# A change to a kernel

A Trainium2 kernel in Tile. Each change is traced through the code before it is run; then its result is given, and at the end why.

## The inputs

From the reference program:

~~~python
kernel_name = 'mk_gnn_resnorm_d2_gnn_r8_4a3870'
~~~

The reference program's inputs, by name, type and shape:

~~~text
x: float32 [12500, 64]
src: int32 [200000]
dst: int32 [200000]
edge_attr_32: float32 [200000, 32]
edge_type_8: int32 [200000]
L0_gnn_u: float32 [16, 32]
L0_gnn_W1: float32 [192, 64]
L0_gnn_b1: float32 [64]
L0_gnn_W2: float32 [160, 64]
L0_gnn_b2: float32 [64]
L1_gnn_fc_weight: float32 [8, 64, 64]
L1_gnn_attn_weight: float32 [8, 128, 1]
~~~

## The kernel

This version passes the check below.

~~~python
from contextlib import ExitStack
import concourse.bass as bass
import concourse.tile as tile
from concourse import mybir
from concourse._compat import with_exitstack
from concourse.bass import ds
from concourse.masks import make_identity
F32 = mybir.dt.float32
BF16 = mybir.dt.bfloat16
I32 = mybir.dt.int32
AF = mybir.ActivationFunctionType
OP = mybir.AluOpType
AX = mybir.AxisListType
ENG = mybir.EngineType
PSUM = bass.MemoryType.PSUM
N, E, D, DE, NR = 12500, 200000, 64, 32, 8
P = 125
EC = 128
NT = N // P
KS = 4
RE = KS * EC
S = 2
K = S * KS
RQ = 4
NCE = -(-E // EC)
NRE = -(-NCE // KS)
NRUN = -(-NRE // RQ) * RQ
NC = NRUN * KS
NG = -(-NRE // S)
W = 96
NWIN = (N + W - 1) // W
LATE = 1
NS = NG + LATE
NQ1 = 4
Q = 3 * NR + 1
C = D + 1
EPS = 1e-5
@with_exitstack
def gnn_kernel(ctx: ExitStack, tc, x, xT, src, dstp, dst, et, eaT, u, W1, b1, W2, b2, fc, aw, out):
    nc = tc.nc
    consts = ctx.enter_context(tc.tile_pool(name="consts", bufs=1))
    keep = ctx.enter_context(tc.tile_pool(name="keep", bufs=1))
    dram = ctx.enter_context(tc.tile_pool(name="dram", bufs=1, space=bass.MemoryType.DRAM))
    fixed = ctx.enter_context(tc.tile_pool(name="fixed", bufs=1, space=PSUM))
    a_tab = dram.tile([N + W, D], F32, name="a_tab")
    b_tab = dram.tile([N, D], F32, name="b_tab")
    z_tab = dram.tile([N * NR, D + 1], F32, name="z_tab")
    d_tab = dram.tile([N + W, Q], BF16, name="d_tab")
    x1_tab = dram.tile([N, D], F32, name="x1_tab")
    bases = dram.tile([3, NRUN], F32, name="bases")
    rel_tab = dram.tile([NRUN, RE], BF16, name="rel_tab")
    ident = consts.tile([128, 128], F32, name="ident")
    make_identity(nc, ident)
    none = consts.tile([P, 1], F32, name="none")
    nc.vector.memset(none, 0.0)
    eps = consts.tile([P, 1], F32, name="eps")
    nc.vector.memset(eps, EPS)
    iota = consts.tile([128, 128], F32, name="iota")
    nc.gpsimd.iota(iota, pattern=[[1, 128]], base=0, channel_multiplier=0,
                   allow_small_or_imprecise_dtypes=True)
    iota_p = consts.tile([128, 1], F32, name="iota_p")
    nc.gpsimd.iota(iota_p, pattern=[[0, 1]], base=0, channel_multiplier=1,
                   allow_small_or_imprecise_dtypes=True)
    minus_p = consts.tile([128, 1], F32, name="minus_p")
    nc.vector.tensor_scalar_mul(minus_p, iota_p, -1.0)
    steps = consts.tile([128, NWIN], F32, name="steps")
    nc.gpsimd.iota(steps, pattern=[[W, NWIN]], base=0, channel_multiplier=0,
                   allow_small_or_imprecise_dtypes=True)
    firsts = consts.tile([P, NT], F32, name="firsts")
    nc.gpsimd.iota(firsts, pattern=[[P, NT]], base=0, channel_multiplier=0,
                   allow_small_or_imprecise_dtypes=True)
    paces = consts.tile([1, NS], F32, name="paces")
    nc.gpsimd.iota(paces, pattern=[[P, NS]], base=0, channel_multiplier=0,
                   allow_small_or_imprecise_dtypes=True)
    ones_row = consts.tile([1, W], BF16, name="ones_row")
    nc.vector.memset(ones_row, 1.0)
    psc = fixed.tile([128, 512], F32, name="psc")
    nc.vector.tensor_copy(psc[:, :128], iota)
    iota_n, iota_r = psc[:EC, :W], psc[:EC, :NR]
    w1x = consts.tile([D, 2, D], F32, name="w1x")
    nc.sync.dma_start(w1x, W1[0:2 * D, :].rearrange("(s i) o -> i s o", s=2))
    w1u = consts.tile([DE, D], F32, name="w1u")
    nc.sync.dma_start(w1u, W1[2 * D + DE:, :])
    w2x = consts.tile([2 * D, D], F32, name="w2x")
    nc.sync.dma_start(w2x, W2[0:2 * D, :])
    w2u = consts.tile([DE, D], F32, name="w2u")
    nc.sync.dma_start(w2u, W2[2 * D:, :])
    u0 = consts.tile([DE, 1], F32, name="u0")
    nc.sync.dma_start(u0, u[0:1, :].rearrange("o c -> c o"))
    c1 = consts.tile([P, D], F32, name="c1")
    nc.sync.dma_start(c1, b1.partition_broadcast(P))
    c2 = consts.tile([P, D], F32, name="c2")
    nc.sync.dma_start(c2, b2.partition_broadcast(P))
    fcw = consts.tile([D, NR, D], F32, name="fcw")
    nc.scalar.dma_start(fcw, fc.rearrange("r i o -> i r o"))
    wsd = consts.tile([D, 2, NR], F32, name="wsd")
    src_i = keep.tile([EC, NC], I32, name="src_i")
    nc.scalar.dma_start(src_i, src)
    et_i = keep.tile([EC, NC], I32, name="et_i")
    nc.scalar.dma_start(et_i, et)
    dst_i = keep.tile([EC, NC], I32, name="dst_i")
    nc.scalar.dma_start(dst_i, dstp)
    rel = keep.tile([EC, NC], F32, name="rel")
    base_b = keep.tile([EC, NRUN], F32, name="base_b")
    row_i = keep.tile([EC, NC], I32, name="row_i")
    nc.vector.scalar_tensor_tensor(row_i, src_i, float(NR), et_i, OP.mult, OP.add)
    base_row = keep.tile([1, NRUN], I32, name="base_row")
    count_row = keep.tile([1, NRUN], I32, name="count_row")
    runs_more = keep.tile([1, 1], I32, name="runs_more")
    slot_row = keep.tile([1, NS + 1], I32, name="slot_row")
    dqs = []
    for j in range(2):
        t = keep.tile([P, Q], BF16, name=f"dq{j}")
        nc.vector.memset(t[:, 3 * NR:], 1.0)
        dqs.append(t)
    nodes = ctx.enter_context(ExitStack())
    npool = nodes.enter_context(tc.tile_pool(name="nodes", bufs=1))
    xa = npool.tile([2 * D, N + W], F32, name="xa")
    nc.gpsimd.memset(xa[D:, :], 0.0)
    for j in range(4):
        s = slice(j * (N // 4), (j + 1) * (N // 4))
        nc.sync.dma_start(xa[:D, s], xT[:, s])
    aws = []
    for j in range(4):
        t = npool.tile([128, S, D], F32, name=f"aw{j}")
        for s in range(S):
            nc.scalar.dma_start(t[W:, s, :], W1[2 * D:2 * D + DE, :])
        aws.append(t)
    with (
        tc.tile_pool(name="pre", bufs=1) as pre,
        tc.tile_pool(name="pre2", bufs=2) as pre2,
        tc.tile_pool(name="pre_ps", bufs=2, space=PSUM) as pps,
    ):
        for c, wu in ((c1, w1u), (c2, w2u)):
            ps = pps.tile([P, 4, 2 * D], F32, tag="ab", name="ps_c")
            nc.tensor.matmul(ps[:, 0, :D], u0.to_broadcast([DE, P]), wu, start=True, stop=True)
            nc.vector.tensor_add(c, c, ps[:, 0, :D])
        for j in range(NT // 4):
            ps = pps.tile([P, 4, 2 * D], F32, tag="ab", name="ps_ab")
            for i in range(4):
                t = j * 4 + i
                nc.tensor.matmul(ps[:, i, :], xa[:D, t * P:(t + 1) * P], w1x, start=True, stop=True)
            a_s = pre2.tile([P, 4, D], F32, name="a_s", bufs=4)
            b_s = pre2.tile([P, 4, D], F32, name="b_s", bufs=4)
            nc.scalar.copy(b_s, ps[:, :, D:])
            nc.vector.tensor_add(a_s, ps[:, :, :D], c1[:, None, :].to_broadcast([P, 4, D]))
            rows = slice(j * 4 * P, (j + 1) * 4 * P)
            nc.sync.dma_start(b_tab[rows, :].rearrange("(i p) d -> p i d", p=P), b_s)
            nc.scalar.dma_start(a_tab[rows, :].rearrange("(i p) d -> p i d", p=P), a_s)
        zero = pre.tile([W, D], F32, name="zero")
        nc.vector.memset(zero, 0.0)
        nc.scalar.dma_start(a_tab[N:, :], zero)
        zero_q = pre.tile([W, Q], BF16, name="zero_q")
        nc.vector.memset(zero_q, 0.0)
        nc.scalar.dma_start(d_tab[N:, :], zero_q)
        NQ = NRUN // RQ
        dg = pre.tile([NQ, RQ, RE], I32, name="dg")
        nc.sync.dma_start(dg, dst.rearrange("(q r) e -> q r e", r=RQ))
        low = pre.tile([NQ, RQ], F32, name="low")
        nc.vector.tensor_reduce(low, dg, AX.X, OP.min)
        nc.sync.dma_start(bases[0].rearrange("(q r) -> q r", r=RQ), low)
        dr = pre.tile([NQ, RQ, RE], BF16, name="dr")
        nc.vector.tensor_sub(dr, dg, low.unsqueeze(2).to_broadcast([NQ, RQ, RE]))
        nc.sync.dma_start(rel_tab.rearrange("(q r) e -> q r e", r=RQ), dr)
        high = pre.tile([NQ, RQ], F32, name="high")
        nc.vector.tensor_reduce(high, dg, AX.X, OP.max)
        nc.vector.tensor_sub(high, high, low)
        past = pre.tile([NQ, RQ, NWIN], F32, name="past")
        nc.vector.tensor_tensor(past, steps[:NQ, None, :].to_broadcast([NQ, RQ, NWIN]),
                                high.unsqueeze(2).to_broadcast([NQ, RQ, NWIN]), OP.is_le)
        count = pre.tile([NQ, RQ], F32, name="count")
        nc.vector.tensor_reduce(count, past, AX.X, OP.add)
        nc.sync.dma_start(bases[1].rearrange("(q r) -> q r", r=RQ), count)
        begun = pre.tile([NQ, RQ, NT], F32, name="begun")
        nc.vector.tensor_tensor(begun, firsts[:NQ, None, :].to_broadcast([NQ, RQ, NT]),
                                low.unsqueeze(2).to_broadcast([NQ, RQ, NT]), OP.is_le)
        at = pre.tile([NQ, RQ], F32, name="at")
        nc.vector.tensor_reduce(at, begun, AX.X, OP.add)
        nc.vector.tensor_scalar(at, at, -1.0, float(P), OP.add, OP.mult)
        nc.sync.dma_start(bases[2].rearrange("(q r) -> q r", r=RQ), at)
        both = pre.tile([1, 3, NRUN], F32, name="both")
        nc.sync.dma_start(both, bases.rearrange("(o s) r -> o s r", o=1))
        nc.vector.tensor_copy(base_row, both[:, 0, :])
        nc.vector.tensor_copy(count_row, both[:, 1, :])
        more = pre.tile([1, 1], F32, name="more")
        nc.vector.tensor_reduce(more, both[:, 1, :], AX.X, OP.max)
        one = pre.tile([1, 1], F32, name="one")
        nc.vector.tensor_scalar(one, more, 1.5, None, OP.is_lt)
        nc.vector.tensor_scalar(more, more, 1.5, float(NRUN), OP.is_ge, OP.mult)
        nc.vector.tensor_copy(runs_more, more)
        lo = [pre.tile([1, 2 * NS], F32, name=f"lo{i}") for i in range(2)]
        for t in lo:
            nc.vector.memset(t, float(N))
        nc.vector.tensor_reduce(lo[0][:, :NG - 1], both[:, 2, S:].rearrange("o (g s) -> o g s", s=S), AX.X, OP.min)
        step = 1
        while step < NS:
            nc.vector.tensor_tensor(lo[1][:, :NS], lo[0][:, :NS], lo[0][:, step:step + NS], OP.min)
            lo.reverse()
            step *= 2
        up = [pre.tile([1, 2 * NS], F32, name=f"up{i}") for i in range(2)]
        for t in up:
            nc.vector.memset(t, float(P))
        nc.vector.scalar_tensor_tensor(up[0][:, NS:], lo[0][:, :NS], one, paces, OP.mult, OP.subtract)
        step = 1
        while step < NS:
            nc.vector.tensor_tensor(up[1][:, NS:], up[0][:, NS:], up[0][:, NS - step:2 * NS - step], OP.min)
            up.reverse()
            step *= 2
        done = pre.tile([1, NS], F32, name="done")
        nc.vector.scalar_tensor_tensor(done, up[0][:, NS:], float(P), paces, OP.min, OP.add)
        nc.vector.tensor_copy(slot_row[:, NS:], done[:, NS - 1:])
        nc.vector.tensor_scalar(slot_row[:, :NS], done, -float(P), 0.0, OP.add, OP.max)
        nc.sync.dma_start(base_b, bases[0].partition_broadcast(EC))
        nc.vector.tensor_sub(
            rel.rearrange("p (r k) -> p r k", k=KS), dst_i.rearrange("p (r k) -> p r k", k=KS),
            base_b.unsqueeze(2).to_broadcast([EC, NRUN, KS]))
        for s in range(2):
            awb = pre2.tile([D, NR, D], F32, name="awb")
            nc.scalar.dma_start(awb, aw[:, s * D:(s + 1) * D].partition_broadcast(D))
            nc.vector.tensor_mul(awb, awb, fcw)
            nc.vector.tensor_reduce(wsd[:, s, :], awb, AX.X, OP.add)
    def window_of(row, at, *engines):
        return nc.values_load(row[0:1, at], engines=engines, min_val=0, max_val=N - 1,
                              skip_runtime_bounds_check_because="a destination, so a node")
    def each_window(body):
        last = nc.values_load(runs_more[0:1, 0:1], min_val=0, max_val=NRUN)
        with tc.For_i(0, last) as r:
            n = nc.values_load(count_row[0:1, ds(r, 1)], min_val=1, max_val=NWIN)
            with tc.For_i(1, n) as w:
                body(r, w)
    def spread(psum, row, n):
        ps = psum.tile([W, n, 512], F32, name="ps_row")
        for s in range(n):
            nc.tensor.matmul(ps[:, s, :RE], ones_row, row[:, s, :], start=True, stop=True)
        return ps[:, :, :RE]
    def choose(work, rel_of, n):
        oh = work.tile([EC, n * KS, W], F32, name="oh")
        nc.vector.tensor_tensor(oh, iota_n[:, None, :].to_broadcast([EC, n * KS, W]),
                                rel_of.unsqueeze(2).to_broadcast([EC, n * KS, W]), OP.is_equal)
        return oh
    def gather(to, table, idx, chunks):
        for k in range(chunks):
            nc.gpsimd.indirect_dma_start(
                out=to[:, k, :], out_offset=None, in_=table[:, :],
                in_offset=bass.IndirectOffsetOnAxis(ap=idx[:, k:k + 1], axis=0))
        if chunks < to.shape[1]:
            nc.gpsimd.memset(to[:, chunks:, :], 0.0)
    def further(work, r, w):
        chunks = ds(r * KS, KS)
        idx = work.tile([EC, KS], I32, name="x_idx")
        nc.vector.tensor_copy(idx, src_i[:, chunks])
        rl = work.tile([EC, KS], F32, name="x_rel")
        nc.vector.tensor_scalar(rl, dst_i[:, chunks], base_b[:, ds(r, 1)], None, OP.subtract)
        nc.vector.tensor_scalar(rl, rl, steps[:, ds(w, 1)], None, OP.subtract)
        row_i = work.tile([1, RE], I32, name="x_row_i")
        nc.sync.dma_start(row_i, dst[ds(r, 1), :])
        nc.vector.tensor_scalar(row_i, row_i, base_b[0:1, ds(r, 1)], None, OP.subtract)
        row = work.tile([1, 1, RE], BF16, name="x_row")
        nc.vector.tensor_scalar(row[:, 0, :], row_i, steps[0:1, ds(w, 1)], None, OP.subtract)
        base = nc.s_assert_within(
            window_of(base_row, ds(r, 1), ENG.DVE, ENG.SP) + w * W, 0, N - 1,
            skip_runtime_bounds_check_because="the window holds a destination of the run")
        return idx, rl, row, base
    def sum0(work, psum, n, chunks, idx, rel_of, row_of, ea_of, wins_of, aw_t):
        row = row_of()
        cb = work.tile([128, n, RE], F32, name="cb", bufs=4)
        nc.sync.dma_start(cb[W:, :, :], ea_of.rearrange("r c e -> c r e"))
        for s, b in enumerate(wins_of(ENG.SP)):
            nc.sync.dma_start(aw_t[:W, s, :], a_tab[ds(b, W), :])
        bg = work.tile([EC, n * KS, D], F32, name="bg", bufs=4)
        gather(bg, b_tab, idx, chunks)
        yield
        ps_row = spread(psum, row, n)
        yield
        nc.vector.tensor_scalar(cb[:W, :, :], ps_row, iota_p[:W], None, OP.is_equal)
        yield
        pm = psum.tile([EC, n * KS, D], F32, name="pm")
        for k in range(n * KS):
            s, i = divmod(k, KS)
            nc.tensor.matmul(pm[:, k, :], cb[:, s, i * EC:(i + 1) * EC], aw_t[:, s, :], start=True, stop=True)
        oh = choose(work, rel_of, n)
        yield
        msg = work.tile([EC, n * KS, D], F32, name="msg")
        nc.vector.tensor_add(msg, pm, bg)
        nc.scalar.activation(msg, msg, AF.Relu)
        yield
        pa = psum.tile([128, n, W], F32, name="pa")
        for k in range(n * KS):
            s, i = divmod(k, KS)
            nc.tensor.matmul(pa[D:, s, :], msg[:, k, :], oh[:, k, :], start=(i == 0), stop=(i == KS - 1))
        yield
        wins = wins_of(ENG.DVE)
        yield
        for s, b in enumerate(wins):
            mine = xa[D:, ds(b, W)]
            nc.vector.tensor_add(mine, mine, pa[D:, s, :])
    def parts(work, v, to, shape):
        rest = work.tile(shape, F32, name="rest")
        nc.vector.tensor_copy(to(0), v)
        nc.vector.tensor_sub(rest, v, to(0))
        nc.vector.tensor_copy(to(1), rest)
        nc.vector.tensor_sub(to(2), rest, to(1))
    def finish0(work, psum, n0_of, dq):
        n0 = n0_of(ENG.DVE)
        yield
        xs = work.tile([2 * D, P], F32, name="xs")
        nc.vector.tensor_copy(xs, xa[:, ds(n0, P)])
        n0 = n0_of(ENG.SP)
        xn = work.tile([P, D], F32, name="xn")
        nc.sync.dma_start(xn, x[ds(n0, P), :])
        yield
        po = psum.tile([P, D], F32, name="po")
        nc.tensor.matmul(po, xs, w2x, start=True, stop=True)
        yield
        y = work.tile([P, D], F32, name="y")
        nc.vector.tensor_add(y, po, c2)
        nc.vector.scalar_tensor_tensor(y, y, 0.0, xn, OP.max, OP.add)
        st = work.tile([P, nc.vector.BN_STATS_DIM], F32, name="ln_st")
        nc.vector.bn_stats(out=st, in_=y)
        mv = work.tile([P, nc.vector.BN_AGGR_DIM], F32, name="ln_mv")
        nc.vector.bn_aggr(out=mv, in_=st)
        v = work.tile([P, 1], F32, name="ln_v1")
        nc.scalar.activation(v, mv[:, 1:2], AF.Sqrt, bias=eps)
        yield
        nc.vector.reciprocal(v, v)
        x1 = work.tile([P, D], F32, name="x1")
        nc.vector.tensor_scalar(x1, y, mv[:, 0:1], v, OP.subtract, OP.mult)
        nc.sync.dma_start(x1_tab[ds(n0, P), :], x1)
        yield
        px = psum.tile([D, P], F32, name="px")
        nc.tensor.transpose(px, x1, ident[:P, :P])
        yield
        x1T = work.tile([D, P], F32, name="x1T")
        nc.vector.tensor_copy(x1T, px)
        yield
        pz = psum.tile([P, NR, D], F32, name="pz")
        nc.tensor.matmul(pz, x1T, fcw, start=True, stop=True)
        yield
        pw = psum.tile([P, D], F32, name="pw")
        nc.tensor.matmul(pw[:, :2 * NR], x1T, wsd.rearrange("d s r -> d (s r)"), start=True, stop=True)
        yield
        z = work.tile([P, NR, D + 1], F32, name="z")
        nc.scalar.copy(z[:, :, :D], pz)
        nc.vector.tensor_copy(z[:, :, D], pw[:, :NR])
        nc.sync.dma_start(
            z_tab[ds(n0 * NR, P * NR), :].rearrange("(p r) c -> p (r c)", r=NR),
            z.rearrange("p r c -> p (r c)"))
        parts(work, pw[:, NR:2 * NR], lambda i: dq[:, i * NR:(i + 1) * NR], [P, NR])
        nc.sync.dma_start(d_tab[ds(n0, P), :], dq)
    def slot(i):
        return lambda engine: nc.values_load(
            slot_row[0:1, i:i + 1], engines=[engine], min_val=0, max_val=N - P,
            skip_runtime_bounds_check_because="the first node of a tile")
    def span(g):
        n = min(S, NRE - g * S)
        return n, min(n * KS, NCE - g * K), slice(g * K, g * K + n * KS)
    def row_load(work, g):
        def load():
            n = span(g)[0]
            row = work.tile([1, n, RE], BF16, name="row", bufs=4)
            nc.sync.dma_start(row, rel_tab[g * S:g * S + n, :].rearrange("(o s) e -> o s e", o=1))
            return row
        return load
    def wins_load(g):
        return lambda engine: [window_of(base_row, slice(g * S + s, g * S + s + 1), engine) for s in range(span(g)[0])]
    def all_of(pieces):
        for _ in pieces:
            pass
    class Banks:
        def __init__(self, pool, tags={}, **bufs):
            self.pool, self.tags, self.bufs = pool, tags, bufs
        def tile(self, shape, dt, name):
            return self.pool.tile(shape, dt, name=name, tag=self.tags.get(name, name), bufs=self.bufs.get(name, 1))
    groups, slots = {}, {}
    def group(g):
        if 0 <= g < NG:
            next(groups[g], None)
    def node(i):
        if 0 <= i < NS:
            next(slots[i], None)
    with (
        tc.tile_pool(name="l0", bufs=2) as work,
        tc.tile_pool(name="l0_ps", bufs=1, space=PSUM) as pool,
        tc.manual_schedule(),
    ):
        psum = Banks(pool, {"po": "small", "pw": "small"})
        for i in range(-3, NS + 2):
            g = i + 3
            if g < NG:
                n, chunks, c = span(g)
                groups[g] = sum0(work, psum, n, chunks, src_i[:, c], rel[:, c], row_load(work, g),
                                 eaT[g * S:g * S + n], wins_load(g), aws[g % 4])
            if 0 <= i < NS:
                slots[i] = finish0(work, psum, slot(i), dqs[i % 2])
            group(i + 3)
            node(i - 2)
            group(i)
            node(i - 1)
            node(i - 2)
            group(i)
            group(i + 2)
            group(i)
            node(i)
            node(i - 1)
            node(i - 2)
            node(i - 1)
            group(i)
            node(i)
            node(i - 1)
            group(i + 3)
            group(i + 1)
            node(i)
    with (
        tc.tile_pool(name="r0", bufs=1) as work,
        tc.tile_pool(name="r0_ps", bufs=1, space=PSUM) as psum,
    ):
        def more0(r, w):
            idx, rl, row, base = further(work, r, w)
            all_of(sum0(work, psum, 1, KS, idx, rl, lambda: row, eaT[ds(r, 1)], lambda engine: [base], aws[0]))
        each_window(more0)
    with (
        tc.tile_pool(name="r0n", bufs=1) as work,
        tc.tile_pool(name="r0n_ps", bufs=1, space=PSUM) as psum,
    ):
        begin = nc.values_load(slot_row[0:1, NS:], min_val=0, max_val=N)
        with tc.For_i(begin, N, P) as n0:
            at = nc.s_assert_within(n0, 0, N - P, skip_runtime_bounds_check_because="the first node of a tile")
            all_of(finish0(work, psum, lambda engine: at, dqs[0]))
    nodes.close()
    late = ctx.enter_context(tc.tile_pool(name="late", bufs=1))
    acc = late.tile([C, N + W], F32, name="acc")
    top = late.tile([C, N + W], F32, name="top")
    for t in (acc, top):
        nc.scalar.copy(t, none[:D + 1].to_broadcast([C, N + W]))
    def sum1(work, psum, n, chunks, idx, rel_of, et_of, row_of, wins_of):
        row = row_of()
        dw = work.tile([W, n, Q], BF16, name="dw", bufs=4)
        for s, b in enumerate(wins_of(ENG.SP)):
            nc.sync.dma_start(dw[:, s, :], d_tab[ds(b, W), :])
        zg = work.tile([EC, n * KS, C], F32, name="zg", bufs=4)
        gather(zg, z_tab, idx, chunks)
        yield
        off = work.tile([W, n, RE], BF16, name="off")
        for s in range(S):
            if s < n:
                ps_row = psum.tile([W, 512], F32, name="ps_row")
                nc.tensor.matmul(ps_row[:, :RE], ones_row, row[:, s, :], start=True, stop=True)
                nc.scalar.activation(off[:, s, :], ps_row[:, :RE], AF.Abs, bias=minus_p[:W])
            yield
        ohT = work.tile([W, n, RE], BF16, name="ohT", bufs=3)
        nc.scalar.activation(ohT, off, AF.Relu, bias=1.0, scale=-1.0)
        yield
        oh = choose(work, rel_of, n)
        yield
        pq = psum.tile([EC, n * KS, Q + 4], F32, name="pq")
        for k in range(n * KS):
            s, i = divmod(k, KS)
            nc.tensor.matmul(pq[:, k, :Q], ohT[:, s, i * EC:(i + 1) * EC], dw[:, s, :], start=True, stop=True)
        yield
        er = work.tile([EC, n * KS, NR], F32, name="er")
        nc.vector.tensor_tensor(er, iota_r[:, None, :].to_broadcast([EC, n * KS, NR]),
                                et_of.unsqueeze(2).to_broadcast([EC, n * KS, NR]), OP.is_equal)
        ed = work.tile([EC, n * KS, 3, NR], F32, name="ed")
        nc.vector.tensor_tensor(ed, pq[:, :, :3 * NR].rearrange("p k (j r) -> p k j r", j=3),
                                er.unsqueeze(2).to_broadcast([EC, n * KS, 3, NR]), OP.mult)
        e = work.tile([EC, n * KS], F32, name="e")
        nc.vector.tensor_reduce(e, ed.rearrange("p k j r -> p k (j r)"), AX.X, OP.add)
        yield
        nc.vector.tensor_add(e, e, zg[:, :, D])
        nc.vector.scalar_tensor_tensor(e, e, 0.0, pq[:, :, 3 * NR], OP.max, OP.mult)
        pt = psum.tile([128, n * (W + EC)], F32, name="pt")
        tp = pt[:EC, :n * W].rearrange("p (s w) -> p s w", s=n)
        tt = pt[:W, n * W:].rearrange("p (s e) -> p s e", s=n)
        t = work.tile([EC, n, W], F32, name="t")
        for i in range(KS):
            for s in range(n):
                k = s * KS + i
                to = t if i == KS - 1 else tp
                if i == 0:
                    nc.vector.tensor_scalar(to[:, s, :], oh[:, k, :], e[:, k:k + 1], None, OP.mult)
                else:
                    nc.vector.scalar_tensor_tensor(to[:, s, :], oh[:, k, :], e[:, k:k + 1], tp[:, s, :],
                                                   OP.mult, OP.max)
        for s in range(n):
            nc.tensor.transpose(tt[:, s, :], t[:, s, :], ident[:EC, :EC])
        yield
        m = work.tile([W, n], F32, name="m")
        nc.vector.tensor_reduce(m, tt, AX.X, OP.max)
        mq = work.tile([W, n, 3], BF16, name="mq")
        parts(work, m, lambda i: mq[:, :, i], [W, n])
        yield
        for k in range(n * KS):
            s, i = divmod(k, KS)
            nc.tensor.matmul(pq[:, k, Q:Q + 3], ohT[:, s, i * EC:(i + 1) * EC], mq[:, s, :], start=True, stop=True)
        yield
        em = work.tile([EC, n * KS], F32, name="em")
        nc.vector.tensor_reduce(em, pq[:, :, Q:Q + 3], AX.X, OP.add)
        nc.vector.tensor_sub(e, e, em)
        wz = work.tile([EC, n * KS, C], F32, name="wz")
        nc.scalar.activation(pq[:, :, Q + 3], e, AF.Exp)
        nc.scalar.activation(wz[:, :, D], e, AF.Exp)
        yield
        nc.vector.tensor_mul(wz[:, :, :D], zg[:, :, :D], pq[:, :, Q + 3:].to_broadcast([EC, n * KS, D]))
        yield
        pb = psum.tile([C, n, 512], F32, name="pb")[:, :, :4 * W].rearrange("c s (j w) -> c s j w", j=4)
        ph = pb[:, :, 3, :]
        for s in range(n):
            nc.tensor.matmul(pb[:, s, 0, :], m[:, s:s + 1].to_broadcast([W, C]), ident[:W, :W],
                             start=True, stop=True)
        for k in range(n * KS):
            s, i = divmod(k, KS)
            nc.tensor.matmul(ph[:, s, :], wz[:, k, :], oh[:, k, :], start=(i == 0), stop=(i == KS - 1))
        yield
        wins = wins_of(ENG.DVE)
        yield
        d = work.tile([C, n, W], F32, name="d")
        for s, b in enumerate(wins):
            most = top[:, ds(b, W)]
            nc.vector.tensor_sub(d[:, s, :], most, pb[:, s, 0, :])
            nc.vector.tensor_max(most, most, pb[:, s, 0, :])
        r = work.tile([C, 2, n, W], F32, name="r")
        fe = work.tile([C, n, W], F32, name="fe")
        nc.scalar.activation(r[:, 0, :, :], d, AF.Relu)
        nc.scalar.activation(fe, r[:, 0, :, :], AF.Exp, scale=-1.0)
        nc.scalar.activation(r[:, 1, :, :], d, AF.Relu, scale=-1.0)
        nc.scalar.activation(pb[:, :, 1, :], r[:, 1, :, :], AF.Exp, scale=-1.0)
        yield
        for s, b in enumerate(wins):
            mine = acc[:, ds(b, W)]
            nc.vector.tensor_mul(pb[:, s, 2, :], ph[:, s, :], fe[:, s, :])
            nc.vector.tensor_mul(mine, mine, pb[:, s, 1, :])
            nc.vector.tensor_add(mine, mine, pb[:, s, 2, :])
    def finish1(work, psum, n0_of, y, mv):
        n0 = n0_of(ENG.DVE)
        yield
        own = work.tile([C, P], F32, name="own")
        nc.vector.tensor_copy(own, acc[:, ds(n0, P)])
        n0 = n0_of(ENG.SP)
        xn = work.tile([P, D], F32, name="xn1")
        nc.sync.dma_start(xn, x1_tab[ds(n0, P), :])
        yield
        pl = psum.tile([P, C], F32, name="pl")
        nc.tensor.transpose(pl, own, ident[:C, :C])
        yield
        den = work.tile([P, 1], F32, name="den")
        nc.vector.tensor_scalar_max(den, pl[:, D:], 1e-30)
        nc.vector.reciprocal(den, den)
        nc.vector.scalar_tensor_tensor(y, pl[:, :D], den, xn, OP.mult, OP.add)
        st = work.tile([P, nc.vector.BN_STATS_DIM], F32, name="ln_st")
        nc.vector.bn_stats(out=st, in_=y)
        nc.vector.bn_aggr(out=mv, in_=st)
    def scale1(work, n0s_of, y, mv):
        n = len(n0s_of)
        v = work.tile([P, n], F32, name="ln_v")
        nc.scalar.activation(v, mv[:, :n, 1], AF.Sqrt, bias=eps)
        again = work.tile([1, 1], F32, name="again")
        nc.scalar.activation(again, none[:1], AF.Exp)
        nc.vector.reciprocal(v, v)
        for j, n0_of in enumerate(n0s_of):
            nc.vector.tensor_scalar(y[:, j, :], y[:, j, :], mv[:, j, 0:1], v[:, j:j + 1], OP.subtract, OP.mult)
            nc.sync.dma_start(out[ds(n0_of(ENG.SP), P), :], y[:, j, :])
    with (
        tc.tile_pool(name="l1", bufs=2) as work,
        tc.tile_pool(name="l1_ps", bufs=1, space=PSUM) as pool,
        tc.manual_schedule(),
    ):
        psum = Banks(pool, pq=2)
        groups, slots, ys = {}, {}, {}
        for i in range(-3, NS + 2):
            g = i + 3
            if g < NG:
                n, chunks, c = span(g)
                groups[g] = sum1(work, psum, n, chunks, row_i[:, c], rel[:, c], et_i[:, c],
                                 row_load(work, g), wins_load(g))
            j = i - 1
            if 0 <= j < NS:
                if j % NQ1 == 0:
                    ys[j // NQ1] = (work.tile([P, NQ1, D], F32, name="y1"),
                                    work.tile([P, NQ1, nc.vector.BN_AGGR_DIM], F32, name="ln_mv"))
                y, mv = ys[j // NQ1]
                slots[j] = finish1(work, psum, slot(j), y[:, j % NQ1, :], mv[:, j % NQ1, :])
            group(i + 3)
            group(i + 2)
            group(i)
            group(i + 2)
            group(i + 2)
            group(i + 1)
            group(i - 1)
            node(i - 1)
            group(i)
            group(i)
            group(i + 1)
            group(i - 1)
            group(i)
            node(i - 2)
            group(i - 1)
            node(i - 1)
            group(i)
            group(i)
            group(i + 1)
            node(i - 1)
            j = i - 2
            if 0 <= j < NS and (j % NQ1 == NQ1 - 1 or j == NS - 1):
                scale1(work, [slot(q) for q in range(j - j % NQ1, j + 1)], *ys[j // NQ1])
    with (
        tc.tile_pool(name="r1", bufs=1) as work,
        tc.tile_pool(name="r1_ps", bufs=1, space=PSUM) as psum,
    ):
        def more1(r, w):
            idx, rl, row, base = further(work, r, w)
            chunks = ds(r * KS, KS)
            etx = work.tile([EC, KS], I32, name="x_et")
            nc.vector.tensor_copy(etx, et_i[:, chunks])
            nc.vector.tensor_copy(idx, row_i[:, chunks])
            all_of(sum1(work, psum, 1, KS, idx, rl, etx, lambda: row, lambda engine: [base]))
        each_window(more1)
    with (
        tc.tile_pool(name="r1n", bufs=1) as work,
        tc.tile_pool(name="r1n_ps", bufs=1, space=PSUM) as psum,
    ):
        begin = nc.values_load(slot_row[0:1, NS:], min_val=0, max_val=N)
        with tc.For_i(begin, N, P) as n0:
            at = nc.s_assert_within(n0, 0, N - P, skip_runtime_bounds_check_because="the first node of a tile")
            y = work.tile([P, 1, D], F32, name="y1")
            mv = work.tile([P, 1, nc.vector.BN_AGGR_DIM], F32, name="ln_mv")
            all_of(finish1(work, psum, lambda engine: at, y[:, 0, :], mv[:, 0, :]))
            scale1(work, [lambda engine: at], y, mv)
def kernel(x, src, dst, edge_attr_32, edge_type_8, L0_gnn_u, L0_gnn_W1, L0_gnn_b1, L0_gnn_W2,
           L0_gnn_b2, L1_gnn_fc_weight, L1_gnn_attn_weight):
    import numpy as np
    import concourse.bacc as bacc
    from concourse.bass_utils import run_bass_kernel_spmd
    x, src, dst, ea, et = (np.asarray(a) for a in (x, src, dst, edge_attr_32, edge_type_8))
    more = NC * EC - E
    srcp, etp, dstp, dstr = (np.pad(a, (0, more), mode="edge") for a in (src, et, dst, dst))
    dstp[E:] = 1 << 20
    by_chunk = [a.reshape(NC, EC).T for a in (srcp, dstp, etp)]
    eap = np.pad(ea, ((0, more), (0, 0)))
    given = {
        "x": x,
        "xT": x.T,
        "src": by_chunk[0],
        "dstp": by_chunk[1],
        "dst": dstr.reshape(NRUN, RE),
        "et": by_chunk[2],
        "eaT": eap.reshape(NRUN, RE, DE).transpose(0, 2, 1),
        "u": L0_gnn_u,
        "W1": L0_gnn_W1,
        "b1": L0_gnn_b1,
        "W2": L0_gnn_W2,
        "b2": L0_gnn_b2,
        "fc": L1_gnn_fc_weight,
        "aw": np.asarray(L1_gnn_attn_weight)[:, :, 0],
    }
    nc = bacc.Bacc("TRN2", target_bir_lowering=False, num_devices=1)
    arrays, args = {}, []
    for name, a in given.items():
        a = np.ascontiguousarray(a)
        arrays[f"in_{name}"] = a
        args.append(nc.dram_tensor(f"in_{name}", a.shape, mybir.dt.from_np(a.dtype), kind="ExternalInput").ap())
    args.append(nc.dram_tensor("out", (N, D), F32, kind="ExternalOutput").ap())
    with tile.TileContext(nc) as tc:
        gnn_kernel(tc, *args)
    r = run_bass_kernel_spmd(nc, [arrays], core_ids=[0])
    return r.results[0]["out"]
~~~

## The check

Each version is built for the chip and then run in the instruction-level simulator with its race detector on. The run must end, and the outputs must be finite and agree with the reference within bounds. A version can fail by a data race, a semaphore race, a deadlock, NaN or inf, wrong values, a read of memory that it has not written, or a refusal by the build. The simulator fills memory that was never written with NaN and refuses most reads of bytes that still belong to an earlier tile. Tile gives a tile its slot at its first write; tiles of one tag take their slots in the order in which the code first writes them, while other ready work may be reordered; a deadlock over slots is found when the kernel is built.

## Change 1, to the kernel above

~~~diff
--- before.py
+++ after.py
@@ -29,8 +29,10 @@
 NG = -(-NRE // S)
 W = 96
 NWIN = (N + W - 1) // W
+FIRST = 90
 LATE = 1
 NS = NG + LATE
+NSL = NS - FIRST
 NQ1 = 4
 Q = 3 * NR + 1
 C = D + 1
@@ -69,9 +71,11 @@
     firsts = consts.tile([P, NT], F32, name="firsts")
     nc.gpsimd.iota(firsts, pattern=[[P, NT]], base=0, channel_multiplier=0,
                    allow_small_or_imprecise_dtypes=True)
-    paces = consts.tile([1, NS], F32, name="paces")
-    nc.gpsimd.iota(paces, pattern=[[P, NS]], base=0, channel_multiplier=0,
+    paces = consts.tile([1, NSL], F32, name="paces")
+    nc.gpsimd.iota(paces, pattern=[[P, NSL]], base=0, channel_multiplier=0,
                    allow_small_or_imprecise_dtypes=True)
+    one_f = consts.tile([1, 1], F32, name="one_f")
+    nc.vector.memset(one_f, 1.0)
     ones_row = consts.tile([1, W], BF16, name="ones_row")
     nc.vector.memset(ones_row, 1.0)
     psc = fixed.tile([128, 512], F32, name="psc")
@@ -107,7 +111,7 @@
     base_row = keep.tile([1, NRUN], I32, name="base_row")
     count_row = keep.tile([1, NRUN], I32, name="count_row")
     runs_more = keep.tile([1, 1], I32, name="runs_more")
-    slot_row = keep.tile([1, NS + 1], I32, name="slot_row")
+    slot_row = keep.tile([1, NSL + 1], I32, name="slot_row")
     dqs = []
     for j in range(2):
         t = keep.tile([P, Q], BF16, name=f"dq{j}")
@@ -197,19 +201,19 @@
             nc.vector.tensor_tensor(lo[1][:, :NS], lo[0][:, :NS], lo[0][:, step:step + NS], OP.min)
             lo.reverse()
             step *= 2
-        up = [pre.tile([1, 2 * NS], F32, name=f"up{i}") for i in range(2)]
+        up = [pre.tile([1, 2 * NSL], F32, name=f"up{i}") for i in range(2)]
         for t in up:
             nc.vector.memset(t, float(P))
-        nc.vector.scalar_tensor_tensor(up[0][:, NS:], lo[0][:, :NS], one, paces, OP.mult, OP.subtract)
+        nc.vector.scalar_tensor_tensor(up[0][:, NSL:], lo[0][:, FIRST:NS], one, paces, OP.mult, OP.subtract)
         step = 1
-        while step < NS:
-            nc.vector.tensor_tensor(up[1][:, NS:], up[0][:, NS:], up[0][:, NS - step:2 * NS - step], OP.min)
+        while step < NSL:
+            nc.vector.tensor_tensor(up[1][:, NSL:], up[0][:, NSL:], up[0][:, NSL - step:2 * NSL - step], OP.min)
             up.reverse()
             step *= 2
-        done = pre.tile([1, NS], F32, name="done")
-        nc.vector.scalar_tensor_tensor(done, up[0][:, NS:], float(P), paces, OP.min, OP.add)
-        nc.vector.tensor_copy(slot_row[:, NS:], done[:, NS - 1:])
-        nc.vector.tensor_scalar(slot_row[:, :NS], done, -float(P), 0.0, OP.add, OP.max)
+        done = pre.tile([1, NSL], F32, name="done")
+        nc.vector.scalar_tensor_tensor(done, up[0][:, NSL:], float(P), paces, OP.min, OP.add)
+        nc.vector.tensor_copy(slot_row[:, NSL:], done[:, NSL - 1:])
+        nc.vector.tensor_scalar(slot_row[:, :NSL], done, -float(P), 0.0, OP.add, OP.max)
         nc.sync.dma_start(base_b, bases[0].partition_broadcast(EC))
         nc.vector.tensor_sub(
             rel.rearrange("p (r k) -> p r k", k=KS), dst_i.rearrange("p (r k) -> p r k", k=KS),
@@ -233,8 +237,8 @@
         for s in range(n):
             nc.tensor.matmul(ps[:, s, :RE], ones_row, row[:, s, :], start=True, stop=True)
         return ps[:, :, :RE]
-    def choose(work, rel_of, n):
-        oh = work.tile([EC, n * KS, W], F32, name="oh")
+    def choose(work, rel_of, n, bufs=2):
+        oh = work.tile([EC, n * KS, W], F32, name="oh", bufs=bufs)
         nc.vector.tensor_tensor(oh, iota_n[:, None, :].to_broadcast([EC, n * KS, W]),
                                 rel_of.unsqueeze(2).to_broadcast([EC, n * KS, W]), OP.is_equal)
         return oh
@@ -258,7 +262,7 @@
         row = work.tile([1, 1, RE], BF16, name="x_row")
         nc.vector.tensor_scalar(row[:, 0, :], row_i, steps[0:1, ds(w, 1)], None, OP.subtract)
         base = nc.s_assert_within(
-            window_of(base_row, ds(r, 1), ENG.DVE, ENG.SP) + w * W, 0, N - 1,
+            window_of(base_row, ds(r, 1), ENG.DVE, ENG.SP, ENG.Activation) + w * W, 0, N - 1,
             skip_runtime_bounds_check_because="the window holds a destination of the run")
         return idx, rl, row, base
     def sum0(work, psum, n, chunks, idx, rel_of, row_of, ea_of, wins_of, aw_t):
@@ -349,7 +353,7 @@
         nc.sync.dma_start(d_tab[ds(n0, P), :], dq)
     def slot(i):
         return lambda engine: nc.values_load(
-            slot_row[0:1, i:i + 1], engines=[engine], min_val=0, max_val=N - P,
+            slot_row[0:1, i - FIRST:i - FIRST + 1], engines=[engine], min_val=0, max_val=N - P,
             skip_runtime_bounds_check_because="the first node of a tile")
     def span(g):
         n = min(S, NRE - g * S)
@@ -376,7 +380,7 @@
         if 0 <= g < NG:
             next(groups[g], None)
     def node(i):
-        if 0 <= i < NS:
+        if i in slots:
             next(slots[i], None)
     with (
         tc.tile_pool(name="l0", bufs=2) as work,
@@ -390,7 +394,7 @@
                 n, chunks, c = span(g)
                 groups[g] = sum0(work, psum, n, chunks, src_i[:, c], rel[:, c], row_load(work, g),
                                  eaT[g * S:g * S + n], wins_load(g), aws[g % 4])
-            if 0 <= i < NS:
+            if FIRST <= i < NS:
                 slots[i] = finish0(work, psum, slot(i), dqs[i % 2])
             group(i + 3)
             node(i - 2)
@@ -422,7 +426,7 @@
         tc.tile_pool(name="r0n", bufs=1) as work,
         tc.tile_pool(name="r0n_ps", bufs=1, space=PSUM) as psum,
     ):
-        begin = nc.values_load(slot_row[0:1, NS:], min_val=0, max_val=N)
+        begin = nc.values_load(slot_row[0:1, NSL:], min_val=0, max_val=N)
         with tc.For_i(begin, N, P) as n0:
             at = nc.s_assert_within(n0, 0, N - P, skip_runtime_bounds_check_because="the first node of a tile")
             all_of(finish0(work, psum, lambda engine: at, dqs[0]))
@@ -437,7 +441,7 @@
         dw = work.tile([W, n, Q], BF16, name="dw", bufs=4)
         for s, b in enumerate(wins_of(ENG.SP)):
             nc.sync.dma_start(dw[:, s, :], d_tab[ds(b, W), :])
-        zg = work.tile([EC, n * KS, C], F32, name="zg", bufs=4)
+        zg = work.tile([EC, n * KS, C], F32, name="zg", bufs=5)
         gather(zg, z_tab, idx, chunks)
         yield
         off = work.tile([W, n, RE], BF16, name="off")
@@ -447,12 +451,13 @@
                 nc.tensor.matmul(ps_row[:, :RE], ones_row, row[:, s, :], start=True, stop=True)
                 nc.scalar.activation(off[:, s, :], ps_row[:, :RE], AF.Abs, bias=minus_p[:W])
             yield
-        ohT = work.tile([W, n, RE], BF16, name="ohT", bufs=3)
+        ohT = work.tile([W, n, RE], BF16, name="ohT", bufs=4)
         nc.scalar.activation(ohT, off, AF.Relu, bias=1.0, scale=-1.0)
         yield
-        oh = choose(work, rel_of, n)
+        oh = choose(work, rel_of, n, bufs=3)
         yield
         pq = psum.tile([EC, n * KS, Q + 4], F32, name="pq")
+        score = pq[:, :, Q + 3]
         for k in range(n * KS):
             s, i = divmod(k, KS)
             nc.tensor.matmul(pq[:, k, :Q], ohT[:, s, i * EC:(i + 1) * EC], dw[:, s, :], start=True, stop=True)
@@ -467,27 +472,39 @@
         nc.vector.tensor_reduce(e, ed.rearrange("p k j r -> p k (j r)"), AX.X, OP.add)
         yield
         nc.vector.tensor_add(e, e, zg[:, :, D])
-        nc.vector.scalar_tensor_tensor(e, e, 0.0, pq[:, :, 3 * NR], OP.max, OP.mult)
-        pt = psum.tile([128, n * (W + EC)], F32, name="pt")
-        tp = pt[:EC, :n * W].rearrange("p (s w) -> p s w", s=n)
-        tt = pt[:W, n * W:].rearrange("p (s e) -> p s e", s=n)
+        nc.vector.scalar_tensor_tensor(score, e, 0.0, pq[:, :, 3 * NR], OP.max, OP.mult)
+        pt = psum.tile([128, n * (EC + W + 1)], F32, name="pt")
+        tt = pt[:W, :n * EC].rearrange("p (s e) -> p s e", s=n)
+        rows = pt[:C, n * EC:n * (EC + W)].rearrange("p (s w) -> p s w", s=n)
+        column = pt[:W, n * (EC + W):]
+        oe = work.tile([EC, n * KS, W], F32, name="oe")
+        nc.vector.tensor_mul(oe, oh, score.unsqueeze(2).to_broadcast([EC, n * KS, W]))
         t = work.tile([EC, n, W], F32, name="t")
-        for i in range(KS):
-            for s in range(n):
-                k = s * KS + i
-                to = t if i == KS - 1 else tp
-                if i == 0:
-                    nc.vector.tensor_scalar(to[:, s, :], oh[:, k, :], e[:, k:k + 1], None, OP.mult)
-                else:
-                    nc.vector.scalar_tensor_tensor(to[:, s, :], oh[:, k, :], e[:, k:k + 1], tp[:, s, :],
-                                                   OP.mult, OP.max)
+        nc.vector.tensor_reduce(t, oe.rearrange("p (s i) w -> p s w i", s=n), AX.X, OP.max)
         for s in range(n):
             nc.tensor.transpose(tt[:, s, :], t[:, s, :], ident[:EC, :EC])
         yield
+        wins, wins_a = wins_of(ENG.DVE), wins_of(ENG.Activation)
+        yield
         m = work.tile([W, n], F32, name="m")
         nc.vector.tensor_reduce(m, tt, AX.X, OP.max)
+        for s in range(n):
+            nc.tensor.matmul(rows[:, s, :], m[:, s:s + 1].to_broadcast([W, C]), ident[:W, :W],
+                             start=True, stop=True)
+        yield
+        most = work.tile([C, n, W], F32, name="most")
+        d = work.tile([C, n, W], F32, name="d")
+        for s in range(S):
+            if s < n:
+                nc.vector.tensor_max(most[:, s, :], top[:, ds(wins[s], W)], rows[:, s, :])
+                nc.vector.tensor_sub(d[:, s, :], top[:, ds(wins[s], W)], most[:, s, :])
+                nc.scalar.copy(top[:, ds(wins_a[s], W)], most[:, s, :])
+            yield
+        for s in range(n):
+            nc.tensor.matmul(column[:, s:s + 1], most[0:1, s, :], one_f, start=True, stop=True)
+        yield
         mq = work.tile([W, n, 3], BF16, name="mq")
-        parts(work, m, lambda i: mq[:, :, i], [W, n])
+        parts(work, column, lambda i: mq[:, :, i], [W, n])
         yield
         for k in range(n * KS):
             s, i = divmod(k, KS)
@@ -495,46 +512,26 @@
         yield
         em = work.tile([EC, n * KS], F32, name="em")
         nc.vector.tensor_reduce(em, pq[:, :, Q:Q + 3], AX.X, OP.add)
-        nc.vector.tensor_sub(e, e, em)
+        nc.vector.tensor_sub(e, score, em)
         wz = work.tile([EC, n * KS, C], F32, name="wz")
-        nc.scalar.activation(pq[:, :, Q + 3], e, AF.Exp)
         nc.scalar.activation(wz[:, :, D], e, AF.Exp)
-        yield
-        nc.vector.tensor_mul(wz[:, :, :D], zg[:, :, :D], pq[:, :, Q + 3:].to_broadcast([EC, n * KS, D]))
-        yield
-        pb = psum.tile([C, n, 512], F32, name="pb")[:, :, :4 * W].rearrange("c s (j w) -> c s j w", j=4)
-        ph = pb[:, :, 3, :]
-        for s in range(n):
-            nc.tensor.matmul(pb[:, s, 0, :], m[:, s:s + 1].to_broadcast([W, C]), ident[:W, :W],
-                             start=True, stop=True)
+        for k in range(n * KS):
+            nc.scalar.activation(wz[:, k, :D], zg[:, k, :D], AF.Copy, scale=wz[:, k, D:])
+        pb = psum.tile([C, 2, n, W], F32, name="pb")
+        nc.scalar.activation(pb[:, 0, :, :], d, AF.Exp)
+        yield
         for k in range(n * KS):
             s, i = divmod(k, KS)
-            nc.tensor.matmul(ph[:, s, :], wz[:, k, :], oh[:, k, :], start=(i == 0), stop=(i == KS - 1))
-        yield
-        wins = wins_of(ENG.DVE)
-        yield
-        d = work.tile([C, n, W], F32, name="d")
-        for s, b in enumerate(wins):
-            most = top[:, ds(b, W)]
-            nc.vector.tensor_sub(d[:, s, :], most, pb[:, s, 0, :])
-            nc.vector.tensor_max(most, most, pb[:, s, 0, :])
-        r = work.tile([C, 2, n, W], F32, name="r")
-        fe = work.tile([C, n, W], F32, name="fe")
-        nc.scalar.activation(r[:, 0, :, :], d, AF.Relu)
-        nc.scalar.activation(fe, r[:, 0, :, :], AF.Exp, scale=-1.0)
-        nc.scalar.activation(r[:, 1, :, :], d, AF.Relu, scale=-1.0)
-        nc.scalar.activation(pb[:, :, 1, :], r[:, 1, :, :], AF.Exp, scale=-1.0)
+            nc.tensor.matmul(pb[:, 1, s, :], wz[:, k, :], oh[:, k, :], start=(i == 0), stop=(i == KS - 1))
         yield
         for s, b in enumerate(wins):
             mine = acc[:, ds(b, W)]
-            nc.vector.tensor_mul(pb[:, s, 2, :], ph[:, s, :], fe[:, s, :])
-            nc.vector.tensor_mul(mine, mine, pb[:, s, 1, :])
-            nc.vector.tensor_add(mine, mine, pb[:, s, 2, :])
+            nc.vector.tensor_mul(mine, mine, pb[:, 0, s, :])
+            nc.vector.tensor_add(mine, mine, pb[:, 1, s, :])
     def finish1(work, psum, n0_of, y, mv):
-        n0 = n0_of(ENG.DVE)
-        yield
+        n0 = n0_of(ENG.Activation)
         own = work.tile([C, P], F32, name="own")
-        nc.vector.tensor_copy(own, acc[:, ds(n0, P)])
+        nc.scalar.copy(own, acc[:, ds(n0, P)])
         n0 = n0_of(ENG.SP)
         xn = work.tile([P, D], F32, name="xn1")
         nc.sync.dma_start(xn, x1_tab[ds(n0, P), :])
@@ -556,52 +553,58 @@
         again = work.tile([1, 1], F32, name="again")
         nc.scalar.activation(again, none[:1], AF.Exp)
         nc.vector.reciprocal(v, v)
+        shift = work.tile([P, n], F32, name="ln_shift")
+        nc.vector.scalar_tensor_tensor(shift, mv[:, :n, 0], -1.0, v, OP.mult, OP.mult)
+        yield
         for j, n0_of in enumerate(n0s_of):
-            nc.vector.tensor_scalar(y[:, j, :], y[:, j, :], mv[:, j, 0:1], v[:, j:j + 1], OP.subtract, OP.mult)
+            nc.scalar.activation(y[:, j, :], y[:, j, :], AF.Identity, bias=shift[:, j:j + 1], scale=v[:, j:j + 1])
             nc.sync.dma_start(out[ds(n0_of(ENG.SP), P), :], y[:, j, :])
     with (
         tc.tile_pool(name="l1", bufs=2) as work,
         tc.tile_pool(name="l1_ps", bufs=1, space=PSUM) as pool,
         tc.manual_schedule(),
     ):
-        psum = Banks(pool, pq=2)
-        groups, slots, ys = {}, {}, {}
-        for i in range(-3, NS + 2):
+        psum = Banks(pool, pq=2, pb=2)
+        groups, slots, ys, scales = {}, {}, {}, {}
+        for i in range(-3, NS + 4):
             g = i + 3
             if g < NG:
                 n, chunks, c = span(g)
                 groups[g] = sum1(work, psum, n, chunks, row_i[:, c], rel[:, c], et_i[:, c],
                                  row_load(work, g), wins_load(g))
-            j = i - 1
-            if 0 <= j < NS:
-                if j % NQ1 == 0:
-                    ys[j // NQ1] = (work.tile([P, NQ1, D], F32, name="y1"),
-                                    work.tile([P, NQ1, nc.vector.BN_AGGR_DIM], F32, name="ln_mv"))
-                y, mv = ys[j // NQ1]
-                slots[j] = finish1(work, psum, slot(j), y[:, j % NQ1, :], mv[:, j % NQ1, :])
+            q, at = divmod(i - 2 - FIRST, NQ1)
+            if FIRST <= i - 2 < NS:
+                if at == 0:
+                    ys[q] = (work.tile([P, NQ1, D], F32, name="y1"),
+                             work.tile([P, NQ1, nc.vector.BN_AGGR_DIM], F32, name="ln_mv"))
+                y, mv = ys[q]
+                slots[i - 2] = finish1(work, psum, slot(i - 2), y[:, at, :], mv[:, at, :])
             group(i + 3)
+            group(i - 1)
+            group(i - 1)
             group(i + 2)
             group(i)
-            group(i + 2)
+            group(i - 1)
+            for q in scales:
+                next(scales[q], None)
             group(i + 2)
             group(i + 1)
+            group(i)
+            group(i)
+            group(i)
             group(i - 1)
-            node(i - 1)
-            group(i)
-            group(i)
+            group(i - 2)
+            group(i)
+            group(i)
+            group(i + 2)
             group(i + 1)
-            group(i - 1)
-            group(i)
             node(i - 2)
-            group(i - 1)
-            node(i - 1)
-            group(i)
-            group(i)
-            group(i + 1)
-            node(i - 1)
-            j = i - 2
-            if 0 <= j < NS and (j % NQ1 == NQ1 - 1 or j == NS - 1):
-                scale1(work, [slot(q) for q in range(j - j % NQ1, j + 1)], *ys[j // NQ1])
+            node(i - 3)
+            node(i - 2)
+            q, at = divmod(i - 3 - FIRST, NQ1)
+            if FIRST <= i - 3 < NS and (at == NQ1 - 1 or i - 3 == NS - 1):
+                scales = {q: scale1(work, [slot(j) for j in range(i - 3 - at, i - 2)], *ys[q])}
+                next(scales[q])
     with (
         tc.tile_pool(name="r1", bufs=1) as work,
         tc.tile_pool(name="r1_ps", bufs=1, space=PSUM) as psum,
@@ -618,13 +621,13 @@
         tc.tile_pool(name="r1n", bufs=1) as work,
         tc.tile_pool(name="r1n_ps", bufs=1, space=PSUM) as psum,
     ):
-        begin = nc.values_load(slot_row[0:1, NS:], min_val=0, max_val=N)
+        begin = nc.values_load(slot_row[0:1, NSL:], min_val=0, max_val=N)
         with tc.For_i(begin, N, P) as n0:
             at = nc.s_assert_within(n0, 0, N - P, skip_runtime_bounds_check_because="the first node of a tile")
             y = work.tile([P, 1, D], F32, name="y1")
             mv = work.tile([P, 1, nc.vector.BN_AGGR_DIM], F32, name="ln_mv")
             all_of(finish1(work, psum, lambda engine: at, y[:, 0, :], mv[:, 0, :]))
-            scale1(work, [lambda engine: at], y, mv)
+            all_of(scale1(work, [lambda engine: at], y, mv))
 def kernel(x, src, dst, edge_attr_32, edge_type_8, L0_gnn_u, L0_gnn_W1, L0_gnn_b1, L0_gnn_W2,
            L0_gnn_b2, L1_gnn_fc_weight, L1_gnn_attn_weight):
     import numpy as np
~~~

### Trace

**Step 1. Hunks in order.**
- Constants: `FIRST = 90`, `NSL = NS - FIRST`.
- `paces` becomes NSL wide and `slot_row` NSL + 1; `one_f` [1,1] is new.
- `up` becomes 2 * NSL wide and `done` NSL wide; `up[0][:, NSL:]` reads `lo[0][:, FIRST:NS]`.
- `choose` gains `bufs`, tag `oh`.
- `further` loads the window register on Activation too.
- `slot(i)` indexes `i - FIRST`; `node` tests `i in slots`; layer 0 makes slots from 90 on.
- `sum1`: `zg` 5 slots, `ohT` 4, `oh` 3; `score` lives in `pq`; `pt` is laid out anew; `oe`, `most` and `column` are new; `top` is written by ScalarE; `pb` is smaller; yields move.
- `finish1` copies on ScalarE and loses a yield; `scale1` becomes a generator.
- The layer 1 loop has a new call order, `pb=2`, and range to NS + 4.
- The tail uses NSL and `all_of(scale1(...))`.

**Step 2. Slot arithmetic.** NCE = 1563, NRE = 391, NG = 196, NS = 197, NSL = 107. Does the shortened table still reach every node? 107 × 125 = 13375 exceeds 12500. Entry k holds min(lo[90+k], previous + 125), so it advances at most one tile per slot. At k = 106, lo = 12500 when `one` is 1, and the later `For_i(begin, N, P)` covers any rest. `slot(90)` reads column 0 and `slot(196)` column 106; column 107 is `done[:, NSL-1:]`. The suffix minimum `lo[i]` is still paired with absolute slot i, so a node tile is finished only after its groups. This holds.

**Step 3. Operands.** Does any VectorE instruction take two PSUM tensors? `scalar_tensor_tensor(score, e, 0.0, pq[...])` takes one; `tensor_mul(oe, oh, score...)` one; `tensor_max(..., top, rows)` one; `tensor_sub(e, score, em)` one; `parts(work, column, ...)` one at a time. The Trainium skill's PSUM page allows one PSUM input. `column` comes from a [1,96] by [1,1] matmul into 96 partitions, and `one_f` is memset earlier. Operands are legal.

**Step 4. PSUM banks in layer 1.** `psc` 1; `ps_row` 1; `pq` 8×29×4 = 928 B, two slots, 2; `pt` 2×225×4 = 1800 B, 1; `pb` 2×2×96×4 = 1536 B, two slots, 2; `pl` 1. The sum is 8 of 8, so it fits.

**Step 5. Segments of `sum1`.** The yields give:
0 loads and gather; 1, 2 `ps_row`/`off`; 3 `ohT`; 4 `oh`; 5 `pq` matmuls; 6 `er`, `ed`, `e`; 7 `score`, `oe`, `t`, transposes; 8 window registers; 9 `m`, `rows`; 10, 11 `most`, `d`, `top`; 12 `column`; 13 `mq`; 14 `pq` matmuls with `mq`; 15 `em`, `wz`, `pb[:, 0]`; 16 `pb[:, 1]` matmuls; 17 `acc` update.
That is 17 yields and 18 segments.

**Step 6. Calls per group.** In one iteration the calls are, numbered:
1 `i+3`; 2, 3 `i-1`; 4 `i+2`; 5 `i`; 6 `i-1`; 7 `i+2`; 8 `i+1`; 9, 10, 11 `i`; 12 `i-1`; 13 `i-2`; 14, 15 `i`; 16 `i+2`; 17 `i+1`.
Group g therefore gets 1 call at i = g−3, 3 at g−2, 2 at g−1, 6 at g, 4 at g+1 and 1 at g+2: 17 in all.
The old loop made 1 + 3 + 3 + 6 + 3 = 16 calls for 15 yields, which matched. Now there is one call too few, and nothing after the loop drains `groups`. Segment 17 is never traced in the main loop. The lines `nc.vector.tensor_mul(mine, mine, pb[:, 0, s, :])` and the add into `acc` do not exist for any of the 196 groups. `acc` stays 0 except for `more1` runs, so `pl` is 0, `den` is 1e-30 and y becomes normalized x1 alone. The result would be finite and wrong.

**Step 7. Slot lives under this order.** With the shift, group g executes: segments 1–3 at g−2; 4 at call 8 and 5 at call 17 of g−1; 6 at call 5, 7–9 at calls 9–11, 10–11 at calls 14–15 of g; 12, 13, 14, 15 at calls 2, 3, 6, 12 of g+1; 16 at call 13 of g+2.

- `zg`: call 1 of g−3 to call 12 of g+1. `zg` of g+5 comes at g+2. Five suffice.
- `ohT`: last read call 6 of g+1; g+4 writes at g+2. Four suffice.
- `pq`: first written at call 17 of g−1, last read at call 12 of g+1; g+2 writes at call 17 of g+1. Two suffice.
- `pt`: call 9 of g to call 3 of g+1; the next is call 9 of g+1. One suffices.
- `wz`: call 12 of g+1 to call 13 of g+2; g+2's comes at call 12 of g+3. Two suffice.
- `oh`: written at call 8 of g−1, last read by segment 16, `nc.tensor.matmul(pb[:, 1, s, :], wz[:, k, :], oh[:, k, :], ...)`, at call 13 of g+2. `oh` of g+3 is written at call 8 of g+2, five calls before that read. Groups g, g+1, g+2 and g+3 are then live together, with `choose(work, rel_of, n, bufs=3)`.

**Step 8. Can the fourth `oh` wait harmlessly?** First case, g = 0, i = 2. `oh` of group 3 waits on VectorE for the release of `oh` of group 0, which needs TensorE's segment 16 of group 0 (call 13). In TensorE's traced order, call 9 of the same iteration comes first: transposes of group 2's `t`. That `t` is produced on VectorE by `tensor_reduce(t, oe...)` at call 9, after call 8's blocked `oh` write. VectorE waits for TensorE, which waits for VectorE. The loop stands inside `tc.manual_schedule()`, so the traced order is taken as the issue order; the code of that context is not printed. The Trainium skill describes the VectorE queue as strict FIFO and TensorE matmuls as running in program order, so neither engine steps over its blocked entry. The cycle closes at the third steady iteration, on every run.

**Step 9. Remaining places.** `scales` is replaced only every four slots, and the pending generator is finished in the following iteration; the last slot, 196, starts it at i = 199 and range ends at i = 200, where `next` runs the second half. `finish1` has three segments: `node(i-2)` twice, then `node(i-3)` in the next iteration; i = 200 is not needed, since slot 196 is created at i = 198 and ends at 199 before its scale. Those paths close.

**Step 10. Weighing.** Two faults share one root, 17 calls for 18 segments. The missing `acc` update would show only as wrong values at the end of a run. The `oh` slot cycle is met earlier, when slots are given at build. Only a reordering inside the manual schedule would let the kernel get as far as the wrong values. The forecast is a deadlock over the `oh` slots, with wrong values as second choice.

Verdict before the run: it deadlocks (chance of passing: 2 in 100).

### Result

The version deadlocked.

~~~text
DeadlockException: Deadlock detected!
Tile dw_20044 (needed by I-20051, InstDMACopy from kernel.py::443) is waiting for a slot of tag 'dw' (without tag= or offset=, a tile's tag is its name) of pool 'l1' (bufs=4); all of that tag's slots are held by dw_19555, dw_19650, dw_19776, dw_19910.
Tile oh_19839 (needed by I-19840, InstTensorTensor from kernel.py::242) is waiting for a slot of tag 'oh' (without tag= or offset=, a tile's tag is its name) of pool 'l1' (bufs=3); all of that tag's slots are held by oh_19540, oh_19602, oh_19713.
Tile zg_19919 (needed by I-19922, InstDMACopy from kernel.py::247) is waiting for a slot of tag 'zg' (without tag= or offset=, a tile's tag is its name) of pool 'l1' (bufs=5); all of that tag's slots are held by zg_19463, zg_19508, zg_19564, zg_19659, zg_19785.
If the tiles on a line above must be live at the same time, raise bufs= for their tag or give some of them another tag.
  line 665, in kernel: with tile.TileContext(nc) as tc:
~~~

## Trying a fix

Steps 6 to 8 found it: 17 calls for 18 segments, and segment 16 after the next `oh` write. `oh_19839` is group 3's, held off by `oh_19540`, `oh_19602` and `oh_19713` of groups 0 to 2. A repair must supply a `group(i - 2)` before call 8.

~~~diff
--- before.py
+++ after.py
@@ -586,4 +586,5 @@
             group(i)
             group(i - 1)
+            group(i - 2)
             for q in scales:
                 next(scales[q], None)
~~~

Eighteen calls now meet eighteen segments. Segment 16 reads the oldest `oh` before call 8 writes the fourth, so three slots suffice; segment 17 takes the later `group(i - 2)`, before `node(i - 2)` copies `acc`. The `dw` and `zg` waits lay behind the same block. `pb` has its two slots, `wz` needs at most two, and PSUM stays at eight banks. The remaining risk is a value fault or race in the rewritten maximum or scaling, which the deadlock hid; none is seen. Chance of passing: 84 in 100.

The patched version passed the check.

The run confirms that the added `group(i - 2)` ends the stall and that the rewritten maximum and scaling give accepted values; the patched version was not run on a chip. It cures the fault, adding the missing call and giving up no hunk of the change, though no run tested one hunk alone. "A repair must supply a `group(i - 2)` before call 8" is too strong: one more `group(i)` also puts segment 16 at call 12 of g+1.

## Why change 1 failed

The deciding rule comes from the check's text: tiles of one tag get slots in code order, and a slot cycle stops the build. Where each engine keeps its traced order, a slot's last reader must therefore not wait for work that stands behind the write that reuses the slot. Here segment 16 of group 0 did, through the transposes of group 2. Before the change, 16 calls met 16 segments, and `oh` was last read at the last `group(i)` of iteration g, so each of its two slots was free before the next write into it.

On a chip. The build stops while the instructions are being ordered, so no program exists and nothing reaches a chip.

The trace in hindsight. The forecast was right, and by the right cause; steps 5 to 8 decided it. Step 9 is false in "replaced only every four slots": 107 slots are 26 batches of four and a last one of three, so the last replacement comes after three. The conclusion there stands.

Step 8 rested on the unprinted `tc.manual_schedule()`; the result bears it out. The second fault, the untraced `acc` update, was never reached in a run; the patched version, with 18 calls, does not have it.

To carry over. When a generator pipelined by hand gains or loses yields, count its segments against the calls per group in the loop, then recompute for each tag how many groups are live between first write and last read.
